# A change to a kernel

A Trainium2 kernel in Tile. Each change is traced through the code before it is run; then its result is given, and at the end why.

## The inputs

The reference program's inputs, by name, type and shape:

~~~text
x: float32 [8, 128, 64, 64]
L0_conv_off_w: float32 [27, 128, 3, 3]
L0_conv_off_b: float32 [27]
L0_conv_w: float32 [128, 128, 3, 3]
L0_conv_b: float32 [128]
L0_conv_gamma: float32 [128]
L0_conv_beta: float32 [128]
L1_conv_gate_w: float32 [4, 128]
L1_conv_gate_b: float32 [4]
L1_conv_gate_bias: float32 [4]
L1_conv_expert_w: float32 [4, 128, 128, 3, 3]
L1_conv_expert_b: float32 [4, 128]
L1_conv_shared_w: float32 [128, 128, 3, 3]
L1_conv_shared_b: float32 [128]
~~~

## The kernel

This version passes the check below. Parts that the changes do not touch are left out, as marked.

~~~python
from contextlib import ExitStack
import concourse.bass as bass
import concourse.tile as tile
from concourse import mybir
from concourse._compat import with_exitstack
from concourse.masks import make_identity
F32 = mybir.dt.float32
I32 = mybir.dt.int32
AF = mybir.ActivationFunctionType
ALU = mybir.AluOpType
AX = mybir.AxisListType
PSUM = bass.MemoryType.PSUM
DRAM = bass.MemoryType.DRAM
P = 128
H = W = 64
HW = H * W
HP = WP = H + 2
TAPS = 9
NT = HW // P
CH = 512
NCH = HW // CH
TPC = CH // P
TH = NT // 2
NQ = HP * WP // P
TQ = 4
MARGIN = WP + 1
NE = 4
TOPK = 2
GN_EPS = 1e-5
BN_EPS = 1e-5
REACH = 2
NR = 2 * REACH + 1
T = 4
Q = T + 2 * REACH
HALF = Q * Q
NCOL = 15
NROW = H // T
NB = NROW // 2
GT = 3
NGR = NCOL // GT
M = 3 * T
WB = W + 2
ROWPAD = REACH
NQI = H + 2 * ROWPAD
XSTEP = TAPS * T
YSTEP = TAPS * W
GROW = NR * YSTEP
BLOCK = "block"
OFF_AT = 16
XROW = (NCOL + 1) * T * XSTEP
PLANE = 3 * WB
ROW = 3 * PLANE
# ... lines 53 to 71 left out
):
    nc = tc.nc
    B = x.shape[0]
    const = ctx.enter_context(tc.tile_pool(name="const", bufs=1))
    small = ctx.enter_context(tc.tile_pool(name="small", bufs=2))
    dram = ctx.enter_context(tc.tile_pool(name="dram", bufs=1, space=DRAM))
    gsel = const.tile([P, 32, 4], F32, name="gsel")
# ... lines 79 to 88 left out
    nhalf = const.tile([P, 1], F32, name="nhalf")
    nc.gpsimd.memset(nhalf, -0.5)
    db_sb = const.tile([P, 1], F32, name="db_sb")
    gamma_sb = const.tile([P, 1], F32, name="gamma_sb")
    beta_sb = const.tile([P, 1], F32, name="beta_sb")
    ydram = [dram.tile([P, HW], F32, name=f"yd{b}") for b in range(B)]
    ymv = const.tile([P, 2], F32, name="ymv")
    def rsqrt(dst, var, eps):
        ve = small.tile([P, 1], F32, name="ve")
        nc.vector.tensor_scalar(ve, var, eps, None, ALU.add)
        nc.gpsimd.tensor_tensor(dst, ve, nhalf, ALU.pow)
    def group_affine(ps_s, stats, scale=None, shift=None):
        mv = small.tile([P, 2], F32, name="mv")
        nc.vector.bn_aggr(mv, stats)
        pm = ps_s.tile([P, 4], F32, name="pm", tag="pss")
        nc.tensor.matmul(pm[:, 0:1], lhsT=gsel, rhs=mv[:, 0:1], start=True, stop=True)
        d = small.tile([P, 1], F32, name="d")
        nc.vector.tensor_tensor(d, mv[:, 0:1], pm[:, 0:1], ALU.subtract)
        e = small.tile([P, 1], F32, name="e")
        nc.vector.scalar_tensor_tensor(e, d, d, mv[:, 1:2], ALU.mult, ALU.add)
        pv = ps_s.tile([P, 4], F32, name="pv", tag="pss")
        nc.tensor.matmul(pv[:, 0:1], lhsT=gsel, rhs=e, start=True, stop=True)
        gm = small.tile([P, 1], F32, name="gm")
        nc.vector.tensor_tensor(gm, mv[:, 0:1], d, ALU.subtract)
        if scale is None:
            scale = small.tile([P, 1], F32, name="scale")
            shift = small.tile([P, 1], F32, name="shift")
        rsqrt(scale, pv[:, 0:1], GN_EPS)
        nc.vector.scalar_tensor_tensor(shift, gm, -1.0, scale, ALU.mult, ALU.mult)
        pooled = small.tile([P, 1], F32, name="pooled")
        nc.vector.tensor_tensor(pooled, d, scale, ALU.mult)
        return scale, shift, pooled
    def clear_border(t):
        nc.gpsimd.memset(t[:, 0, :], 0.0)
        nc.gpsimd.memset(t[:, HP - 1, :], 0.0)
        nc.gpsimd.memset(t[:, 1 : HP - 1, 0:1], 0.0)
        nc.gpsimd.memset(t[:, 1 : HP - 1, WP - 1 : WP], 0.0)
    def padded(pool, name):
        t = pool.tile([P, HP, WP], F32, name=name)
        clear_border(t)
        return t
    rowwise = [dram.tile([H, 27, W], F32, name=f"rowwise{b}") for b in range(B)]
    colwise = [dram.tile([TAPS, W, H], F32, name=f"colwise{b}") for b in range(B)]
    tables_y, tables_x = (
        [dram.tile([n], F32, name=f"tab{a}{i}") for i in range(2)]
# ... lines 134 to 136 left out
    steps = const.tile([P, NR], F32, name="steps")
    for r in range(NR):
        nc.gpsimd.memset(steps[:, r : r + 1], float(REACH - r))
    ones_r = const.tile([P, 1], F32, name="ones_r")
# ... lines 141 to 143 left out
    most = const.tile([P, B], F32, name="most")
    pads = [const.tile([P, NQI, W], F32, name=f"pad{i}") for i in range(2)]
    count_i = const.tile([1, 1], I32, name="count_i")
    def dense():
        with ExitStack() as st:
            st.enter_context(tc.manual_schedule())
            a1 = st.enter_context(tc.tile_pool(name="d1", bufs=1))
            a2 = st.enter_context(tc.tile_pool(name="d2", bufs=2))
            a3 = st.enter_context(tc.tile_pool(name="d3", bufs=2))
            a6 = st.enter_context(tc.tile_pool(name="d6", bufs=4))
            ps_c = st.enter_context(tc.tile_pool(name="ps_c", bufs=1, space=PSUM))
            ps_q = st.enter_context(tc.tile_pool(name="ps_q", bufs=3, space=PSUM))
            ps_y = st.enter_context(tc.tile_pool(name="ps_y", bufs=1, space=PSUM))
            picked = [a1.tile([P, NCOL, 2, Q, Q], F32, name=f"picked{i}") for i in range(2)]
# ... lines 158 to 160 left out
            offw_sb = a1.tile([P, TAPS, 32], F32, name="offw_sb")
            nc.gpsimd.memset(offw_sb[:, :, 27:32], 0.0)
            offu_sb = [a1.tile([P, 3, 32], F32, name=f"offu_sb{i}") for i in range(2)]
            offv_sb = a1.tile([P, 3, 32], F32, name="offv_sb")
# ... lines 165 to 167 left out
            offb_sb = a1.tile([P, 1], F32, name="offb_sb")
            nc.gpsimd.memset(offb_sb, 0.0)
            ident = a1.tile([P, P], F32, name="ident")
# ... lines 171 to 175 left out
            nudge = a1.tile([P, 2], F32, name="nudge")
# ... lines 177 to 185 left out
            place_i = a1.tile([P, 2], I32, name="place_i")
            place = a1.tile([P, 2], F32, name="place")
            beside = a1.tile([P, 1], F32, name="beside")
# ... lines 189 to 203 left out
            combos = [a1.tile([P, H // 2, W], F32, name=f"combo{i}") for i in range(2)]
# ... lines 205 to 210 left out
            x_wts = [a1.tile([P, XROW], F32, name=f"xwts{i}") for i in range(3)]
            y_wts = [a1.tile([P, T, 3, W, 3], F32, name=f"ywts{i}") for i in range(2)]
            for t in y_wts:
                nc.gpsimd.memset(t, 0.0)
            samples = [a1.tile([P, 31, 3, WB], F32, name=f"samples{i}") for i in range(2)]
            dw_sb = a1.tile([P, TAPS, P], F32, name="dw_sb")
            ystats = a1.tile([P, B, NB + 1, 6], F32, name="ystats")
            ymvs = a1.tile([P, B, 2], F32, name="ymvs")
            count_f = a1.tile([1, 1], F32, name="count_f")
            nc.scalar.activation(count_f, nhalf[0:1], AF.Sigmoid)
            xts, ss, late = {}, {}, []
            bands = [(b, j) for b in range(B) for j in range(NB)]
            def pause(n):
                for _ in range(n):
                    yield
            def load_quarter(b, q):
                if b >= B:
                    return
                rows = slice(16 * q, 16 * q + 16)
                nc.sync.dma_start(
                    out=pads[b % 2][:, ROWPAD + 16 * q : ROWPAD + 16 * q + 16],
                    in_=x[b].rearrange("c (h w) -> c h w", w=W)[:, rows],
                )
            def chunks(b):
                return [
                    pads[b % 2][:, ROWPAD + 8 * c : ROWPAD + 8 * c + 8].rearrange(
                        "p h w -> p (h w)"
                    )
                    for c in range(NCH)
                ]
            means = {}
            def statistics(b):
                if b >= B:
                    return
                stats = small.tile([P, NCH, 6], F32, name="stats")
                for c, part in enumerate(chunks(b)):
                    nc.vector.bn_stats(stats[:, c, :], part)
                    if c == NCH - 1:
                        means[b] = small.tile([P, 2], F32, name="mv")
                        nc.vector.bn_aggr(means[b], stats)
                    yield
            def tables(b):
                if b == B:
                    return
                pad = pads[b % 2]
                part = chunks(b)
                mv = means.pop(b)
                yield BLOCK
                pm = ps_c.tile([P, CH], F32, name="pm", tag="pc")
                nc.tensor.matmul(pm[:, 0:1], lhsT=gsel, rhs=mv[:, 0:1], start=True, stop=True)
                yield from pause(2)
                d = small.tile([P, 1], F32, name="d")
                nc.vector.tensor_tensor(d, mv[:, 0:1], pm[:, 0:1], ALU.subtract)
                ev = small.tile([P, 1], F32, name="e")
                nc.vector.scalar_tensor_tensor(ev, d, d, mv[:, 1:2], ALU.mult, ALU.add)
                gm = small.tile([P, 1], F32, name="gm")
                nc.vector.tensor_tensor(gm, mv[:, 0:1], d, ALU.subtract)
                yield BLOCK
                pv = ps_c.tile([P, CH], F32, name="pv", tag="pc")
                nc.tensor.matmul(pv[:, 0:1], lhsT=gsel, rhs=ev, start=True, stop=True)
                yield from pause(2)
                ve = small.tile([P, 1], F32, name="ve")
                nc.vector.tensor_scalar(ve, pv[:, 0:1], GN_EPS, None, ALU.add)
                yield from pause(3)
                scale = small.tile([P, 1], F32, name="scale")
                nc.gpsimd.tensor_tensor(scale, ve, nhalf, ALU.pow)
                yield from pause(8)
                shift = small.tile([P, 1], F32, name="shift")
                nc.vector.scalar_tensor_tensor(shift, gm, -1.0, scale, ALU.mult, ALU.mult)
                yield
                for c in range(NCH):
                    if c in (0, 2, 4, 6) and (b or c < 6):
                        nc.scalar.activation(
                            part[c], part[c], AF.Identity, bias=shift, scale=scale
                        )
                    else:
                        nc.vector.tensor_scalar(part[c], part[c], scale, shift, ALU.mult, ALU.add)
                        yield from pause(2)
                yield from pause(2)
                om = a1.tile([P, 2, HW // 4], F32, name="om", tag="om")
                omr = om[:, 0]
                omc = om[:, 1].rearrange("p (w h) -> p w h", w=W)
                two = omr.rearrange("p (t i w) -> p t i w", i=2, w=W)
                even, odd = two[:, :, 0], two[:, :, 1]
                def combine(j):
                    lo, hi, op = (
                        (0, 2, ALU.subtract), (1, 2, ALU.add), (2, 1, ALU.subtract),
                        (1, 3, ALU.subtract),
                    )[j]
                    for half in range(2):
                        rows = [
                            pad[:, ROWPAD - 1 + H // 2 * half + i :][:, 0 : H // 2 : 2]
                            for i in (lo, hi)
                        ]
                        n = H // 4
                        (nc.vector if b or j == 1 or half == 0 else nc.gpsimd).tensor_tensor(
                            combo_of[j][:, half * n : half * n + n], *rows, op
                        )
                        yield from pause(2)
                combo_of = {1: combos[0], 2: combos[1], 0: combos[0], 3: combos[1]}
                weight_of = {
                    0: offw_sb[:, 0:3], 1: offu_sb[0], 2: offu_sb[1], 3: offw_sb[:, 6:9]
                }
                pcs = {}
                def tap(j, kx):
                    if kx == 1 and b:
                        pcs[j] = ps_c.tile([P, CH], F32, name="pc", tag="pc")
                    elif kx == 1:
                        pcs[j] = ps_q.tile([P, 2, CH], F32, name="pq")[:, 0]
                    lo, hi = max(0, 1 - kx), min(W, W + 1 - kx)
                    for q in range(4):
                        nc.tensor.matmul(
                            pcs[j][32 * q : 32 * q + 32].rearrange("p (h w) -> p h w", w=W)[
                                :, :, lo:hi
                            ],
                            lhsT=weight_of[j][:, kx],
                            rhs=combo_of[j][:, 8 * q : 8 * q + 8, lo + kx - 1 : hi + kx - 1],
                            start=(kx == 1), stop=(kx == 2),
                            skip_group_check=True,
                        )
                def taken(j):
                    return pcs.pop(j).rearrange("p (t w) -> p t w", w=W)
                def block(j):
                    yield BLOCK
                    for kx in (1, 0, 2):
                        tap(j, kx)
                    yield from pause(2)
                quad = omr.rearrange("p (t i w) -> p i t w", i=4, w=W)
                halves = [(t[:, 0 : H // 4], t[:, H // 4 :]) for t in combos]
                def row(k):
                    return pad[:, ROWPAD - 1 + k :][:, 0 : H - 3 : 4]
                def mix(out, a, times, c):
                    if times in (1, -1):
                        op = ALU.add if times == 1 else ALU.subtract
                        nc.vector.tensor_tensor(out, c, a, op)
                    else:
                        nc.vector.scalar_tensor_tensor(out, a, float(times), c, ALU.mult, ALU.add)
                def combine_pair(n):
                    lo, hi = halves[n % 2]
                    for args in (
                        (
                            (lo, row(2), -4, row(4)), (hi, row(1), -4, row(3)),
                            (lo, hi, 1, lo), (hi, hi, -2, lo),
                        ),
                        (
                            (lo, row(2), -1, row(4)), (hi, row(1), -1, row(3)),
                            (lo, hi, 2, lo), (hi, hi, -4, lo),
                        ),
                        (
                            (lo, row(2), -1.25, row(0)), (lo, row(4), 0.25, lo),
                            (hi, row(3), -5, row(5)), (hi, row(1), 4, hi),
                        ),
                    )[n]:
                        mix(*args)
                        yield from pause(1 if n else 2)
                def pair(n):
                    yield BLOCK
                    pc = ps_c.tile([P, CH], F32, name="pc", tag="pc")
                    for i, j in enumerate(((1, 2), (3, 4), (0, 5))[n]):
                        weight = quad_of[j]
                        for kx in (1, 0, 2):
                            lo, hi = max(0, 1 - kx), min(W, W + 1 - kx)
                            for q in range(4):
                                nc.tensor.matmul(
                                    pc[32 * q : 32 * q + 32, CH // 2 * i : CH // 2 * (i + 1)]
                                    .rearrange("p (h w) -> p h w", w=W)[:, :, lo:hi],
                                    lhsT=weight[:, kx],
                                    rhs=halves[n % 2][i][
                                        :, 4 * q : 4 * q + 4, lo + kx - 1 : hi + kx - 1
                                    ],
                                    start=(kx == 1), stop=(kx == 2),
                                    skip_group_check=True,
                                )
                    pcs[n] = pc.rearrange("p (i t w) -> p i t w", i=2, w=W)
                    yield from pause(2)
                if b == 0:
                    for j in (1, 2):
                        yield from combine(j)
                    yield from block(1)
                    nc.scalar.activation(even, taken(1), AF.Identity, bias=offb_sb)
                    yield from combine(0)
                    yield from block(2)
                    yield from combine(3)
                    m2 = taken(2)
                    nc.vector.tensor_tensor(odd, even, m2, ALU.subtract)
                    nc.vector.tensor_tensor(even, even, m2, ALU.add)
                    yield from block(0)
                    nc.vector.tensor_tensor(even, even, taken(0), ALU.add)
                    yield from block(3)
                    nc.vector.tensor_tensor(odd, odd, taken(3), ALU.subtract)
                    yield
                else:
                    yield from combine_pair(0)
                    yield from combine_pair(1)
                    yield from pair(0)
                    first, second = pcs[0][:, 0], pcs[0][:, 1]
                    nc.scalar.activation(quad[:, 0], first, AF.Identity, bias=offb_sb)
                    yield from combine_pair(2)
                    nc.vector.tensor_tensor(quad[:, 1], quad[:, 0], second, ALU.subtract)
                    nc.vector.tensor_tensor(quad[:, 0], quad[:, 0], second, ALU.add)
                    yield from pair(1)
                    first, second = pcs[1][:, 0], pcs[1][:, 1]
                    nc.scalar.copy(quad[:, 3], first)
                    yield from pause(2)
                    nc.vector.tensor_tensor(quad[:, 2], quad[:, 3], second, ALU.add)
                    nc.vector.tensor_tensor(quad[:, 3], quad[:, 3], second, ALU.subtract)
                    yield from pair(2)
                    first, second = pcs[2][:, 0], pcs[2][:, 1]
                    for at, a, times, c in (
                        (0, 2, 1, 0), (2, 2, 3, 0), (1, 3, 2, 1), (3, 3, 6, 1),
                    ):
                        mix(quad[:, at], quad[:, a], times, quad[:, c])
                    nc.vector.tensor_tensor(quad[:, 0], quad[:, 0], first, ALU.add)
                    nc.vector.tensor_tensor(quad[:, 3], quad[:, 3], second, ALU.add)
                    yield
                by_rows = omr.rearrange("p (h w) -> p h w", w=W)
                turned = omc.rearrange("p w h -> p h w")
                for half in (slice(0, H // 8), slice(H // 8, H // 4)):
                    yield from pause(2)
                    if b or half.start == 0:
                        nc.scalar.copy(turned[:, half], by_rows[:, half])
                    else:
                        nc.vector.tensor_copy(turned[:, half], by_rows[:, half])
                yield from pause(4)
                for j in range(4):
                    (nc.sync if b or j % 2 == 0 else nc.scalar).dma_start(
                        out=rowwise[b][H // 4 * j : H // 4 * (j + 1)].rearrange("h s w -> s h w"),
                        in_=omr[32 * j : 32 * j + 27].rearrange("p (h w) -> p h w", w=W),
                    )
                for j in range(4):
                    (nc.sync if b or j % 2 else nc.gpsimd).dma_start(
                        out=colwise[b][:, :, H // 4 * j : H // 4 * (j + 1)],
                        in_=omc[32 * j + 9 : 32 * j + 18],
                    )
                if b == 0:
                    for g in range(2):
                        pick(g)
                nc.vector.tensor_reduce(
                    most[:, b : b + 1], omr, AX.X, ALU.max, apply_absolute_value=True
                )
                yield from pause(16)
                by_row = rowwise[b].rearrange("h (t k u) w -> h t k (u w)", t=3, k=3)
                by_column = []
                def turned_in(engine, k, outs, parts, v):
                    parts = slice(W + parts.start, W + parts.stop)
                    engine.dma_start(
                        out=raw_off[parts, v, 0].rearrange("p (u h) -> p u h", u=3),
                        in_=colwise[b][k::3].rearrange("s w h -> w s h")[outs],
                    )
                for k in range(3):
                    lo, hi = max(0, k - 1), min(H, H + k - 1)
                    places = [(slice(lo, hi), slice(lo + 1 - k, hi + 1 - k), k)]
                    if k == 2:
                        places.append((slice(0, 1), slice(0, 1), 0))
                    if k == 0:
                        places.append((slice(H - 1, H), slice(H - 1, H), 2))
                    for outs, parts, v in places:
                        nc.sync.dma_start(out=raw_off[parts, v], in_=by_row[outs, 0::2, k])
                        by_column.append((k, outs, parts, v))
                for k, *where in by_column:
                    turned_in(nc.sync if b or k == 0 else nc.gpsimd, k, *where)
                yield from pause(50)
                def moved(side, t, *dims):
                    one = raw_off[sides[side], 0, t, 0:1]
                    step = {"v": [6 * W, 3], "j": [1, W], "u": [W + 1, 3]}
                    return bass.AP(
                        tensor=one.tensor, offset=one.offset - 1,
                        ap=[list(one.ap[0])] + [step[d] for d in dims],
                    )
                def store_x(j0, j1, engine):
                    for w, n, slot in ((0, 2, NCOL * T), (W - 2, 2, NCOL * T + 2), (2, NCOL * T, 0)):
                        engine.dma_start(
                            out=bass.AP(
                                tensor=x_table[b].tensor,
                                offset=x_table[b].offset + j0 * XROW + slot * XSTEP,
                                ap=[[XSTEP, n], [XROW, j1 - j0], [1, XSTEP]],
                            ),
                            in_=dist[W + w : W + w + n, j0 * XSTEP : j1 * XSTEP].rearrange(
                                "p (j k) -> p j k", k=XSTEP
                            ),
                        )
                by_y, by_mask = (
                    t.rearrange("p (v j u) -> p v j u", v=3, u=3) for t in (dist[sides[0]], mask)
                )
                by_x = dist[sides[1]].rearrange("p (j u v) -> p j u v", v=3, u=3)
                def nudged(parts):
                    for i in range(2):
                        one = raw_off[parts, 2 * i, 0]
                        nc.vector.tensor_scalar(one, one, nudge[parts, i : i + 1], None, ALU.add)
                def distances_y():
                    nc.vector.tensor_copy(by_y, moved(0, 0, "v", "j", "u"))
                    nc.vector.tensor_copy(by_y[:, :, 0, 0], raw_off[sides[0], :, 0, 2 * W])
                    nc.vector.tensor_copy(by_y[:, :, W - 1, 2], raw_off[sides[0], :, 0, W - 1])
                def distances_x():
                    for out_, in_ in (
                        (by_x, moved(1, 0, "j", "u", "v")),
                        (by_x[:, 0, 0], raw_off[sides[1], :, 0, 2 * W]),
                        (by_x[:, W - 1, 2], raw_off[sides[1], :, 0, W - 1]),
                    ):
                        nc.vector.tensor_scalar(out_, in_, in_tile, None, ALU.add)
                if b:
                    nudged(slice(0, P))
                    distances_y()
                    yield from pause(2)
                    distances_x()
                    store_x(0, NROW // 2, nc.sync)
                    store_x(NROW // 2, NROW, nc.sync)
                    yield from pause(2)
                else:
                    nudged(sides[0])
                    distances_y()
                work = a1.tile([P, NR, YSTEP], F32, name="work", tag="om")
                one_of = lambda i: work[0:W, i]
                def tent(i):
                    nc.scalar.activation(
                        one_of(i), dist[0:W], AF.Abs, bias=steps[0:W, i : i + 1]
                    )
                    yield
                    nc.scalar.activation(one_of(i), one_of(i), AF.Relu, bias=1.0, scale=-1.0)
                def other_tent(i):
                    at, d = REACH - i, dist[0:W]
                    nc.vector.tensor_scalar(
                        one_of(i), d, -1.0, float(1 - at), ALU.mult, ALU.add
                    )
                    nc.vector.scalar_tensor_tensor(
                        one_of(i), d, float(1 + at), one_of(i), ALU.add, ALU.min
                    )
                    nc.vector.tensor_scalar(one_of(i), one_of(i), 0.0, None, ALU.max)
                for out_, in_ in (
                    (by_mask, moved(0, 1, "v", "j", "u")),
                    (by_mask[:, :, 0, 0], raw_off[sides[0], :, 1, 2 * W]),
                    (by_mask[:, :, W - 1, 2], raw_off[sides[0], :, 1, W - 1]),
                ):
                    nc.scalar.activation(out_, in_, AF.Sigmoid)
                yield from pause(2)
                def store_y(i, n, rows=slice(0, H)):
                    nc.sync.dma_start(
                        out=bass.AP(
                            tensor=y_table[b].tensor,
                            offset=y_table[b].offset + rows.start * GROW + i * YSTEP,
                            ap=[[GROW, rows.stop - rows.start], [1, n * YSTEP]],
                        ),
                        in_=work[rows, i : i + n].rearrange("p i n -> p (i n)"),
                    )
                def masked(i):
                    nc.vector.tensor_tensor(work[0:W, i], work[0:W, i], mask, ALU.mult)
                if b:
                    for i in range(NR):
                        yield from tent(i)
                        yield from pause(2)
                        masked(i)
                        yield from pause(2)
                    store_y(0, NR)
                    return
                for i in (3, 4):
                    other_tent(i)
                nudged(sides[1])
                distances_x()
                store_x(0, 2, nc.gpsimd)
                load_x(0, nc.gpsimd)
                for i in (0, 1, 2):
                    for _ in tent(i):
                        pass
                soon = slice(0, 4 * T)
                for i in (3, 0, 4, 1, 2):
                    masked(i)
                    store_y(i, 1, soon)
                for _ in pixels(0):
                    pass
                for k in range(2 * T):
                    load_y(0, k, nc.scalar if k in (1, 4, 7) else nc.sync)
                for _ in statistics(1):
                    pass
                for slots in ((NCOL * T, XROW // XSTEP), (0, 12), (12, 36), (36, NCOL * T)):
                    spread(0, slots)
                store_x(2, 6, nc.gpsimd)
                store_x(6, NROW, nc.sync)
                store_y(0, NR, slice(4 * T, H))
            def load_y(g, k, engine):
                if g >= len(bands):
                    return
                b, j = bands[g]
                h, r = divmod(k, T)
                at = HALF * h + r * Q
                engine.dma_start(
                    out=y_wts[g % 2][at : at + NR * Q, r].rearrange("p a b c -> p (a b c)"),
                    in_=bass.AP(
                        tensor=y_table[b].tensor,
                        offset=y_table[b].offset + (2 * T * j + k) * GROW,
                        ap=[[YSTEP, NR], [0, Q], [1, YSTEP]],
                    ),
                )
            def load_x(g, engine):
                if g >= len(bands):
                    return
                b, j = bands[g]
                for h in range(2):
                    engine.dma_start(
                        out=x_wts[g % 3][HALF * h : HALF * h + HALF],
                        in_=bass.AP(
# ... lines 611 to 615 left out
            def spread(g, slots=(0, XROW // XSTEP), steps_=(0, 1)):
                if g >= len(bands):
                    return
                part = x_wts[g % 3][:, slots[0] * XSTEP : slots[1] * XSTEP]
                if 0 in steps_:
                    nc.scalar.activation(part, part, AF.Abs, bias=column)
                if 1 in steps_:
                    nc.vector.tensor_scalar(part, part, -1.0, 0.0, ALU.add, ALU.min)
            def pick(g):
                b, j = bands[g]
                for h in range(2):
                    one = pads[b % 2][:, 2 * T * j + T * h : 2 * T * j + T * h + 1, 0:1]
                    nc.vector.tensor_copy(
                        picked[g % 2][:, :, h],
                        bass.AP(
                            tensor=one.tensor, offset=one.offset,
                            ap=[list(one.ap[0]), [T, NCOL], [W, Q], [1, Q]],
                        ),
                    )
            def pixels(g):
                xts[g] = a2.tile([P, NCOL, P], F32, name="xt")
                for c0 in range(0, NCOL, 4):
                    n = min(4, NCOL - c0)
                    pt = ps_c.tile([P, 4, P], F32, name="pt", tag="pc")
# ... lines 640 to 647 left out
            def width(q):
                return GT * T + 2 * (q in (0, NGR - 1))
            def weights(n, engine=nc.vector):
# ... lines 651 to 653 left out
                s = a6.tile([P, M, 3 * (GT * T + 2)], F32, name="s")
# ... lines 655 to 668 left out
            def sample(n):
                g, q = divmod(n, NGR)
                s, wide = ss.pop(n), 3 * width(q)
                pq = ps_q.tile([P, 2, CH], F32, name="pq")
# ... lines 673 to 686 left out
                one = t[:, 6:7, 0, 0:1]
                first = 0 if q == 0 else 2 + GT * T * q
                nc.scalar.copy(
                    bass.AP(
# ... lines 691 to 698 left out
            def close(g):
# ... lines 700 to 706 left out
                if j == NB - 1:
                    nc.vector.tensor_copy(t[:, 30, :, inner], t[:, 29, :, inner])
                else:
                    nc.vector.tensor_copy(
                        samples[(g + 1) % 2][:, 2:6, :, inner], t[:, 26:30, :, inner]
                    )
            def conv(g):
                b, j = bands[g]
                o = 2 * T * j - 1
                spans = (
                    [(0, 7)] if j == 0 else [(o, 8)] if j < NB - 1 else [(o, 5), (o + 5, 4)]
                )
                for e, (o, n) in enumerate(spans):
                    py = ps_y.tile([P, CH], F32, name="py")[:, 0 : n * W]
# ... lines 721 to 730 left out
                    y = a3.tile([P, CH], F32, name="y")[:, 0 : n * W]
# ... lines 732 to 751 left out
            def reach():
                near = a1.tile([P, B], F32, name="near")
                nc.vector.tensor_scalar(near, most, float(REACH), None, ALU.is_lt)
                pn = ps_c.tile([P, CH], F32, name="pn", tag="pc")[:, 0:B]
                nc.tensor.matmul(pn[0:1], lhsT=ones_r, rhs=near, start=True, stop=True)
                nc.vector.tensor_reduce(count_f, pn[0:1], AX.X, ALU.add)
                nc.vector.tensor_copy(count_i, count_f)
# ... lines 759 to 779 left out
            AHEAD = 3
            for n in range(AHEAD):
                weights(n, nc.vector if n < AHEAD - 1 else nc.gpsimd)
            HALVES = (0, 32), (32, 64)
            load_x(1, nc.gpsimd)
# ... lines 785 to 789 left out
            PIXELS, BLOCKS, SPREAD = (0, 1, 5, 6), (2, 3, 4, 7), (1, 3, 5, 7)
            def quad_weights():
                v0, v1, v2, v3, v4, v5 = quad_of
                nc.vector.tensor_tensor(v2, v0, v5, ALU.add)
                nc.vector.tensor_tensor(v1, v2, v3, ALU.add)
                nc.vector.tensor_tensor(v2, v2, v3, ALU.subtract)
                nc.vector.scalar_tensor_tensor(v4, v5, 4.0, v0, ALU.mult, ALU.add)
                nc.vector.scalar_tensor_tensor(v3, v3, 2.0, v4, ALU.mult, ALU.add)
                nc.vector.scalar_tensor_tensor(v4, v4, 2.0, v3, ALU.mult, ALU.subtract)
                for v, n in ((v1, -6.0), (v2, -6.0), (v3, 24.0), (v4, 24.0)):
                    nc.scalar.activation(v, v, AF.Copy, scale=1.0 / n)
            def put_off():
                for f, *args in late:
                    f(*args)
                late.clear()
            def tick():
                nonlocal asked
                if not asked:
                    asked = next(made, None) == BLOCK
            for g in range(len(bands) + 1):
                b, j = bands[g] if g < len(bands) else (B, 0)
                if j == NB - 2:
                    for _ in made:
                        pass
                    asked, made, means_of = True, iter(()), statistics(b + 2)
                turned = pixels(g + 1) if g + 1 < len(bands) else iter(())
                for q in range(NGR):
                    if g < len(bands):
# ... lines 818 to 825 left out
                    if q == 1:
                        put_off()
                taps = conv(g - 1) if g else iter(())
                twice = 2 if g and bands[g - 1][1] == NB - 1 else 1
                for done, _ in enumerate(taps):
                    part, odd = divmod(done, twice)
# ... lines 832 to 841 left out
                    if odd == 0 and part in BLOCKS and asked:
                        asked = False
                        tick()
                    for _ in range(3 + (g < NB) if twice == 1 else 1 + done % 2):
                        tick()
                    if odd == 0 and part == 4:
# ... lines 848 to 871 left out
            mstats = a1.tile([P, 6], F32, name="mstats")
            nc.vector.bn_stats(mstats, ymvs[:, :, 0])
            vsum = a1.tile([P, 1], F32, name="vsum")
# ... lines 875 to 879 left out
    def general():
        with ExitStack() as st:
            a1 = st.enter_context(tc.tile_pool(name="g1", bufs=1))
            a2 = st.enter_context(tc.tile_pool(name="g2", bufs=2))
            gp = st.enter_context(tc.tile_pool(name="gp", bufs=8))
            ap4 = st.enter_context(tc.tile_pool(name="ap4", bufs=4))
            gdram = st.enter_context(tc.tile_pool(name="gdram", bufs=1, space=DRAM))
            ps_s = st.enter_context(tc.tile_pool(name="ps_s", bufs=1, space=PSUM))
            ps_o = st.enter_context(tc.tile_pool(name="ps_o", bufs=1, space=PSUM))
            ps_x = st.enter_context(tc.tile_pool(name="ps_x", bufs=1, space=PSUM))
            ps_t = st.enter_context(tc.tile_pool(name="ps_t", bufs=2, space=PSUM))
            ps_y = st.enter_context(tc.tile_pool(name="ps_y", bufs=2, space=PSUM))
            ystats = a1.tile([P, B * NCH, 6], F32, name="ystats")
            ident = a1.tile([P, P], F32, name="ident")
            make_identity(nc, ident)
            offw_sb = a1.tile([P, TAPS, 27], F32, name="offw_sb")
# ... lines 896 to 900 left out
            base = a1.tile([P, NT, 27], F32, name="base")
            gi = a1.tile([P, NT, 3, 3], I32, name="gi", tag="fl_i")
            bb = a1.tile([P, 27], F32, name="bb")
# ... lines 904 to 910 left out
            gj = a1.tile([P, NT, 3, 3], I32, name="gj", tag="fl_i")
# ... lines 912 to 921 left out
            tables = [gdram.tile([MARGIN + HP * WP, 4 * P], F32, name=f"table{i}") for i in range(2)]
            views = [t.rearrange("r (s c) -> r s c", c=P) for t in tables]
            rest = HP * WP - NQ * P
            zeros = a1.tile([MARGIN, P], F32, name="zeros")
# ... lines 926 to 934 left out
            dw_sb = a1.tile([P, TAPS, P], F32, name="dw_sb")
            nc.sync.dma_start(out=dw_sb, in_=dw)
            def prepare(b, made):
# ... lines 938 to 941 left out
                stats = small.tile([P, NCH, 6], F32, name="stats")
# ... lines 943 to 949 left out
                wts = a2.tile([P, NT, TAPS, 4], F32, name="wts")
                idx = a2.tile([P, NT, TAPS], I32, name="idx")
                for h in range(2):
                    po = ps_o.tile([P, TH, 27], F32, name="po")
                    for c in range(TH // TPC):
                        pc = ps_o.tile([27, CH], F32, name="pc")
# ... lines 956 to 965 left out
                        oc = a2.tile([27, CH], F32, name="oc", bufs=1)
# ... lines 967 to 973 left out
                    om = a1.tile([P, TH, 27], F32, name="om")
# ... lines 975 to 979 left out
                    fl_i = a1.tile([P, TH, 18], I32, name="fl_i")
                    nc.vector.tensor_copy(fl_i, pos)
                    fl = a1.tile([P, TH, 18], F32, name="fl")
                    nc.vector.tensor_copy(fl, fl_i)
                    up = a1.tile([P, TH, 18], F32, name="up")
# ... lines 985 to 989 left out
                    lin = a1.tile([P, TH, TAPS], F32, name="lin")
# ... lines 991 to 994 left out
                    wy = a1.tile([P, TH, 18], F32, name="wy")
                    nc.vector.tensor_tensor(wy[:, :, 0:9], up[:, :, 0:9], msk, ALU.mult)
                    nc.vector.tensor_tensor(wy[:, :, 9:18], pos[:, :, 0:9], msk, ALU.mult)
                    for s in range(4):
                        dy, dx = divmod(s, 2)
                        nc.vector.tensor_tensor(
                            wts[:, ts, :, s],
                            wy[:, :, 9 * dy : 9 * dy + 9],
                            (pos if dx else up)[:, :, 9:18],
                            ALU.mult,
                        )
# ... lines 1006 to 1008 left out
                for q in range(0, NQ, TQ):
                    n = min(TQ, NQ - q)
                    tq = a2.tile([P, TQ, P], F32, name="tq")
                    for q4 in range(0, n, 4):
                        n4 = min(4, n - q4)
                        px = ps_x.tile([P, 4, P], F32, name="px")
# ... lines 1015 to 1025 left out
            def sample(b, wts, idx, between):
                for g in range(NCH):
                    py = ps_y.tile([P, CH], F32, name="py")
                    for k in range(TAPS):
                        pt = ps_t.tile([P, TPC, P], F32, name="pt")
                        for j in range(TPC):
                            t = g * TPC + j
                            quad = gp.tile([P, 4 * P], F32, name="quad")
# ... lines 1034 to 1039 left out
                            acc = ap4.tile([P, P], F32, name="acc")
# ... lines 1041 to 1049 left out
                        val = ap4.tile([P, CH], F32, name="val", bufs=2)
# ... lines 1051 to 1054 left out
                    y = a2.tile([P, CH], F32, name="yg")
# ... lines 1056 to 1063 left out
            for b in range(B):
                between = prepare(b + 1, made) if b + 1 < B else iter(())
                sample(b, *made.pop(b), between)
                for _ in between:
                    pass
            nc.vector.bn_aggr(ymv, ystats)
    def layer1():
        yscale = small.tile([P, 1], F32, name="yscale", bufs=1)
        rsqrt(yscale, ymv[:, 1:2], BN_EPS)
        nc.vector.tensor_tensor(yscale, yscale, gamma_sb, ALU.mult)
        yshift = small.tile([P, 1], F32, name="yshift", bufs=1)
        nc.vector.tensor_tensor(yshift, ymv[:, 0:1], yscale, ALU.mult)
        nc.vector.tensor_tensor(yshift, beta_sb, yshift, ALU.subtract)
        with ExitStack() as st:
            st.enter_context(tc.manual_schedule())
            b1 = st.enter_context(tc.tile_pool(name="b1", bufs=1))
            b2 = st.enter_context(tc.tile_pool(name="b2", bufs=2))
            ps_s = st.enter_context(tc.tile_pool(name="ps_s", bufs=1, space=PSUM))
            ps_m = st.enter_context(tc.tile_pool(name="ps_m", bufs=7, space=PSUM))
            NG = 4
            TR = H // 2 // NG
            ident = b1.tile([P, P], F32, name="ident")
# ... lines 1086 to 1090 left out
            lower = b1.tile([P, NE, NE], F32, name="lower")
# ... lines 1092 to 1099 left out
            x1s = inside[0], b1.tile([P, HW], F32, name="x1")
            xts = inside[1], b1.tile([P, HW], F32, name="xt")
            def load(b):
                if b >= B:
                    return
                x1, xt = x1s[b % 2], xts[b % 2]
                for q in range(4):
                    part = slice(q * HW // 4, (q + 1) * HW // 4)
                    nc.sync.dma_start(out=x1[:, part], in_=ydram[b][:, part])
                    nc.sync.dma_start(out=xt[:, part], in_=x[b, :, part])
                loaded[b] = x1, xt
            load(0)
            sw_sb = b1.tile([P, TAPS, P], F32, name="sw_sb")
            ew_sb = b1.tile([P, NE, TAPS, P], F32, name="ew_sb")
            gw_sb = b1.tile([P, NE], F32, name="gw_sb")
            gb_sb = b1.tile([P, NE], F32, name="gb_sb")
            gbias_sb = b1.tile([P, NE], F32, name="gbias_sb")
            eb_sb = b1.tile([P, NE], F32, name="eb_sb")
            sb_sb = b1.tile([P, 1], F32, name="sb_sb")
# ... lines 1119 to 1129 left out
            def prepare(b, made):
                x1, xt = loaded.pop(b)
                stats = small.tile([P, NCH, 6], F32, name="stats")
                for c in range(NCH + 2):
                    if c < NCH:
                        y = x1[:, c * CH : (c + 1) * CH]
                        nc.scalar.activation(y, y, AF.Relu, bias=yshift, scale=yscale)
                        adder = nc.gpsimd if b or c % 2 == 0 else nc.vector
                        adder.tensor_tensor(y, y, xt[:, c * CH : (c + 1) * CH], ALU.add)
                    if c > 1:
# ... lines 1140 to 1143 left out
                mv = small.tile([P, 2], F32, name="mv")
                nc.vector.bn_aggr(mv, stats)
                yield
                pm = ps_s.tile([P, 4], F32, name="pm", tag="pss")
                nc.tensor.matmul(pm[:, 0:1], lhsT=gsel, rhs=mv[:, 0:1], start=True, stop=True)
                yield
                d = small.tile([P, 1], F32, name="d")
                nc.vector.tensor_tensor(d, mv[:, 0:1], pm[:, 0:1], ALU.subtract)
                ev = small.tile([P, 1], F32, name="e")
                nc.vector.scalar_tensor_tensor(ev, d, d, mv[:, 1:2], ALU.mult, ALU.add)
                gm = small.tile([P, 1], F32, name="gm")
                nc.vector.tensor_tensor(gm, mv[:, 0:1], d, ALU.subtract)
                yield
                pv = ps_s.tile([P, 4], F32, name="pv", tag="pss")
                nc.tensor.matmul(pv[:, 0:1], lhsT=gsel, rhs=ev, start=True, stop=True)
                yield
                scale = small.tile([P, 1], F32, name="scale")
                rsqrt(scale, pv[:, 0:1], GN_EPS)
                yield
                shift = small.tile([P, 1], F32, name="shift")
                nc.vector.scalar_tensor_tensor(shift, gm, -1.0, scale, ALU.mult, ALU.mult)
                pooled = small.tile([P, 1], F32, name="pooled")
                nc.vector.tensor_tensor(pooled, d, scale, ALU.mult)
                inv = small.tile([P, 1], F32, name="inv")
                nc.vector.reciprocal(inv, scale)
                def normalise(c):
                    nc.scalar.activation(
                        pad2[:, 1 + 8 * c : 9 + 8 * c, 1 : W + 1],
                        x1[:, c * CH : (c + 1) * CH].rearrange("p (h w) -> p h w", w=W),
                        AF.Identity, bias=shift, scale=scale,
                    )
                yield
                pg = ps_s.tile([P, NE], F32, name="pg", tag="pss")
# ... lines 1177 to 1181 left out
                score = small.tile([P, NE], F32, name="score")
# ... lines 1183 to 1186 left out
                biased = small.tile([P, NE], F32, name="biased")
# ... lines 1188 to 1190 left out
                ahead = small.tile([P, NE, NE], F32, name="ahead")
                nc.vector.tensor_tensor(ahead, others, mine, ALU.is_equal)
                nc.vector.tensor_tensor(ahead, ahead, lower, ALU.mult)
                more = small.tile([P, NE, NE], F32, name="more")
# ... lines 1195 to 1198 left out
                rank = small.tile([P, NE], F32, name="rank")
                nc.vector.tensor_reduce(rank, ahead, AX.X, ALU.add)
                wd = small.tile([P, NE], F32, name="wd")
# ... lines 1202 to 1204 left out
                tot = small.tile([P, 1], F32, name="tot", bufs=1)
# ... lines 1206 to 1208 left out
                mb = small.tile([P, NE], F32, name="mb", bufs=1)
                nc.vector.tensor_tensor(mb, eb_sb, wd, ALU.mult)
                bmix = small.tile([P, 1], F32, name="bmix")
# ... lines 1212 to 1215 left out
                vs = [b1.tile([P, 4 * TR, WP], F32, name="v", bufs=6) for _ in range(NG)]
                def transform(g, which, engine):
# ... lines 1218 to 1222 left out
                    elif which == 2:
                        engine.tensor_tensor(v[:, 3 * TR :], even, odd, ALU.subtract)
                    else:
                        engine.tensor_tensor(
                            v[:, 0 : 2 * TR], pad2[:, r : r + 2 * TR],
                            pad2[:, r + 2 : r + 2 * TR + 2], ALU.subtract,
                        )
                wmix = b2.tile([P, 3, 3, P], F32, name="wmix")
                u1 = b2.tile([P, 3, P], F32, name="u1")
                u2 = b2.tile([P, 3, P], F32, name="u2")
                if b == 0:
# ... lines 1234 to 1236 left out
                    transform(0, 2, nc.gpsimd)
                for kx in range(3) if b == 0 else (slice(0, 3),):
                    part = wmix[:, :, kx]
                    for e in range(NE):
                        nc.vector.scalar_tensor_tensor(
                            part, experts[:, e, :, kx], wd[:, e : e + 1],
                            part if e else shared[:, :, kx], ALU.mult, ALU.add,
                        )
                        if b:
# ... lines 1246 to 1269 left out
            for b in range(B):
                load(b + 2)
                ahead_of = prepare(b + 1, made) if b + 1 < B else iter(())
                vs, us, bmix = made.pop(b)
                for g in range(NG):
                    yo = b2.tile([P, TR, 2, W], F32, name="yo")
                    part = {}
                    def collect(j, pc, g=g, b=b, yo=yo, part=part, bmix=bmix):
                        if j == 1:
                            part["t"] = b2.tile([P, TR, W], F32, name="t1")
                            nc.scalar.activation(part["t"], pc, AF.Identity, bias=bmix, scale=0.5)
                        elif j == 2:
                            for name, sign in (("s", 0.5), ("d", -0.5)):
                                part[name] = b2.tile([P, TR, W], F32, name=name + "12")
# ... lines 1284 to 1286 left out
                        elif j == 0:
                            nc.vector.tensor_tensor(yo[:, :, 0], pc, part["s"], ALU.add)
                        else:
                            nc.vector.tensor_tensor(yo[:, :, 1], part["d"], pc, ALU.subtract)
                            n = 2 * TR * W
# ... lines 1292 to 1295 left out
                    def product(j, kx, pc):
                        rows = {
                            0: slice(0, 2 * TR, 2), 1: slice(2 * TR, 3 * TR),
                            2: slice(3 * TR, 4 * TR), 3: slice(1, 2 * TR, 2),
                        }[j]
                        nc.tensor.matmul(
                            pc, lhsT=us[j][:, kx], rhs=vs[g][:, rows, kx : kx + W],
                            start=(kx == 0), stop=(kx == 2),
                        )
                    order = (1, 2, 0, 3)
                    pcs = {}
                    if b == g == 0:
                        pcs = {j: ps_m.tile([P, TR, W], F32, name="pc") for j in order}
# ... lines 1309 to 1311 left out
                    for j in order:
                        pc = pcs.get(j)
                        if pc is None:
                            pc = ps_m.tile([P, TR, W], F32, name="pc")
# ... lines 1316 to 1321 left out
                        if b == 0:
                            next(first, None)
                        for _ in range(3 if j == 3 else 2):
                            next(ahead_of, None)
                for _ in ahead_of:
# ... lines 1327 to 1335 left out
def kernel(**inputs):
# ... lines 1337 to 1364 left out
    for name, v in laid:
        v = _np.ascontiguousarray(v)
        arrays[f"in_{name}_dram"] = v
        args.append(
            nc.dram_tensor(
# ... lines 1370 to 1372 left out
    args.append(
        nc.dram_tensor(
# ... lines 1375 to 1382 left out
~~~

## The check

Each version is built for the chip and then run in the instruction-level simulator with its race detector on. The run must end, and the outputs must be finite and agree with the reference within bounds. A version can fail by a data race, a semaphore race, a deadlock, NaN or inf, wrong values, a read of memory that it has not written, or a refusal by the build. The simulator fills memory that was never written with NaN and refuses most reads of bytes that still belong to an earlier tile. Tile gives a tile its slot at its first write; tiles of one tag take their slots in the order in which the code first writes them, while other ready work may be reordered; a deadlock over slots is found when the kernel is built. The race detector takes semaphore waits and drains, with what follows from them, as order. Queue order serves between TensorE's matmuls and transposes, except in the row-tile case below; on another engine it does not order a compute instruction's write after an earlier compute instruction's read, whatever the distance. It also counts as data races, when nothing orders them, two engines on one PSUM bank and 32-partition quadrant, reads included; two matmuls from different row tiles of one tiling mode into one bank and quadrant; and two Pool instructions in which different Q7 cores both read or both write the same 16 partitions, the cores being counted from each operand's start partition. A wait on an engine's compute instruction covers its earlier compute instructions. Most reads of SBUF or PSUM bytes last written under another tensor's name are refused, padding included.

## Change 1, to the kernel above

~~~diff
--- before.py
+++ after.py
@@ -362,7 +362,7 @@
                         ),
                     )[n]:
                         mix(*args)
-                        yield from pause(1 if n else 2)
+                        yield from pause((2, 1, 1 + (b > 1))[n])
                 def pair(n):
                     yield BLOCK
                     pc = ps_c.tile([P, CH], F32, name="pc", tag="pc")
@@ -405,9 +405,10 @@
                     yield from pair(0)
                     first, second = pcs[0][:, 0], pcs[0][:, 1]
                     nc.scalar.activation(quad[:, 0], first, AF.Identity, bias=offb_sb)
-                    yield from combine_pair(2)
+                    yield
                     nc.vector.tensor_tensor(quad[:, 1], quad[:, 0], second, ALU.subtract)
                     nc.vector.tensor_tensor(quad[:, 0], quad[:, 0], second, ALU.add)
+                    yield from combine_pair(2)
                     yield from pair(1)
                     first, second = pcs[1][:, 0], pcs[1][:, 1]
                     nc.scalar.copy(quad[:, 3], first)
@@ -469,7 +470,7 @@
                         by_column.append((k, outs, parts, v))
                 for k, *where in by_column:
                     turned_in(nc.sync if b or k == 0 else nc.gpsimd, k, *where)
-                yield from pause(50)
+                yield from pause(50 if b < 2 else 59)
                 def moved(side, t, *dims):
                     one = raw_off[sides[side], 0, t, 0:1]
                     step = {"v": [6 * W, 3], "j": [1, W], "u": [W + 1, 3]}
~~~

### Trace

1. The diff, in order.
 - `combine_pair`: the pause after each mix becomes `(2, 1, 1 + (b > 1))[n]`. Mixes 0 and 1 keep 2 and 1; mix 2 keeps 1 for b=1 and takes 2 for b≥2. Touches combos[0] (`halves[0]`) only in time.
 - `else` branch for b≥1: `combine_pair(2)` moves below the two `quad[:, 1]`/`quad[:, 0]` DVE ops, and a bare `yield` replaces it. Touches `pcs[0]` (tag "pc", ps_c, one slot), quad in `om`, combos[0], pad.
 - `pause(50)` becomes 59 for b≥2: time before raw_off is read.

2. Are the moved values still right? `combine_pair(2)` writes lo/hi of combos[0] from `row(k)` of pad and never touches quad or the PSUM tile. The two DVE ops read quad[:,0] and `second` and never touch combos. They commute. `pair(1)` uses `halves[1]`, and `pair(2)` uses `halves[0]` after all four mixes in either order.

3. Does the mix overwrite combos[0] under the matmuls of `pair(0)`? Those matmuls precede in program order, and Tile tracks that write-after-read and emits the semaphore. The same holds for quad[:,0], written by ACT's Identity and then read by DVE: a tracked cross-engine dependency. ACT and DVE reads of one bank are serialised by Tile's bank tracking; the Trainium skill's PSUM page makes even two reads a collision, so that tracking matters, and it covers these instructions in their new place.

4. The real risk is the single "pc" slot: `pixels` also takes `tag="pc"`. If a `pt` is first written before the last reader of `pcs[n]`, and that reader stands behind work that waits for the `pt`, the slot cannot be released and the build finds a deadlock. `PIXELS` is (0,1,5,6), `BLOCKS` is (2,3,4,7). A resumed part has 1+3 ticks once g≥NB, 1+4 before; other parts have 3 or 4. With `twice` = 2 the ticks are 1 then 2, again 3 per part.

5. Lifetime of `pcs[0]`, counted from the resuming tick. Old: t1 matmuls, t2 pause, t3 ACT and mix 1, t4–t6 mixes 2–4, t7 the DVE reads. New: t1 matmuls, t2 pause, t3 ACT and `yield`, t4 both DVE reads and mix 1. The last reader is now inside the resumed part itself (1+3 = 4 ticks). The window shrinks from 7 ticks to 4, so no `pixels` step falls in it whichever block it lands on.

6. Does the shift move `pair(1)` to a bad block? Its tile lives t1 to t5 (copy at t3, `pause(2)`, DVE ops at t5). For b=1 with g<NB a resumed part has 5 ticks, so t5 stays inside. The request for `pair(1)` moves from t7 to t8; after 5 ticks the next part holds t6–t9, so it lands on the same block.

7. For b≥2, t5 falls in the following part, so at block 4 it would come after a `pixels` step (part 5 is pixels). New mixes sit at t4, t6, t8, t10 and the request at t12. From `pv`'s resume the request for `pair(0)` comes at t37: scale t6, shift t14, chunks t15–t22, mixes t25–t36. The yields of `conv` are in left-out lines, as is the place where `made` becomes `tables`; nine parts (one per tap) is assumed. With `pv` at 2, 3 or 4 once g≥NB the request falls in part 4, 5 or 6, so `pair(0)` resumes at 7. Then part 8 holds t5–t7, part 0 t8–t10, part 1 t11–t13: `pair(1)` resumes at 2 and t5 is in part 3, clear of pixels. The old request at t7 in part 8 gave block 2 as well.

8. Other starts, nine parts: `pair(0)` at 2 or 3 gives a request in part 5 or 6, so block 7 with t5 in part 8; at 4 the request comes in part 7 after its test, so block 2. None yields block 4. With eight parts the old seven-tick window after block 7 would have met part 0's pixels.

9. `pair(2)`: matmuls t1, both readers at t3. It fits any block.

10. Does `pause(59)` leave tables unwritten when bands load? At `j == NB - 2` the loop runs `for _ in made: pass`, which issues every remaining store at the latest when the next image's first band is two away; the loads of the loop are in left-out lines. `om` and `work` share one tag but stay in generator order: the om readers precede `work`'s first write.

11. Weighing: no new operand, shape or tile. The riskiest access is the DVE read of `second` against a `pixels` tile in the same slot; the bare `yield` plus the immediate DVE ops close it at t4. What remains is the unseen scheduling lines. The forecast is a pass, with D as the residual.

Verdict before the run: it passes the check (chance of passing: 90 in 100).

### Result

The version passed the check. It also gave the right result on a Trainium2 chip.

## Why change 1 passed

A near version deadlocked:

~~~text
DeadlockException: Deadlock detected!
Tile pt_1703 (needed by I-1704, InstMatmult from kernel.py::641) is waiting for a slot of tag 'pc' of pool 'ps_c' (bufs=1); all of that tag's slots are held by pc_1668.
If the tiles on a line above must be live at the same time, raise bufs= for their tag or give some of them another tag.
  line 1378, in kernel: with _tile.TileContext(nc) as tc:
~~~

From that version to this one:

~~~diff
--- before.py
+++ after.py
@@ -406,7 +406,8 @@
                     first, second = pcs[0][:, 0], pcs[0][:, 1]
                     nc.scalar.activation(quad[:, 0], first, AF.Identity, bias=offb_sb)
-                    yield from combine_pair(2)
+                    yield
                     nc.vector.tensor_tensor(quad[:, 1], quad[:, 0], second, ALU.subtract)
                     nc.vector.tensor_tensor(quad[:, 0], quad[:, 0], second, ALU.add)
+                    yield from combine_pair(2)
                     yield from pair(1)
                     first, second = pcs[1][:, 0], pcs[1][:, 1]
~~~

The weak place is the single slot of tag 'pc' in `ps_c` (bufs=1), which `pair` and `pixels` share. The rule, seen in the code and the message: no reader of the `pair` tile may stand on its engine behind work that waits for a `pt` which needs that tile's slot.

Both versions use `yield from pause((2, 1, 1 + (b > 1))[n])`, so for b≥2 each mix of `combine_pair(2)` costs two ticks. Counting the `pair(0)` matmuls as tick 1, the near version runs ACT and the first mix at tick 3, later mixes at 5, 7 and 9, and the two reads of `second` only at 11. A resumed part has 1+3 = 4 ticks once g≥NB and later parts 3, so a `pixels` step comes first: pt_1703 waits for a slot that pc_1668 holds. The reads that would free it stand on DVE behind a `spread` step that needs ACT's Abs, and that Abs is queued behind ACT's copy of the `pt`, so the build stops.

Here a bare `yield` leads to both `quad` operations at tick 4, inside the resumed part, and `BLOCKS` shares no number with `PIXELS`. The message does not say which pair made pc_1668; `pair(0)` of an image with b≥2 is likely, since for b=1 the near version keeps the old tick order. The `conv` yields and the `next(turned, None)` steps of `pixels` are left out.

The trace in hindsight. Step 5 decided it: the reads of `pcs[0]` move to tick 4. Recounted, the request at t37 in step 7, the t12 request and the windows in steps 6 to 9 hold. Step 5 compares with the old seven-tick window; the near version's window is 11 ticks, which the trace had no need to count. Steps 7 and 8 rest on nine parts per band, a guess, since the yields of `conv` are left out; step 10 touches band loading that is partly left out. The pass settles the doubts about block 4 for `pair(1)` and about the build's slot order. The chip result was right as well.

To carry over. When pauses are added to a generator that holds a tile in a one-slot tag shared with other interleaved work, count the ticks from the tile's first write to its last reader and check that no other first write of that tag falls between them, or that the last reader stands behind no work that waits for that write.
